# Macaron layer kernel: layer-norm figures split differently between Vector and GpSimd, weight low parts all on Vector, shared-expert units spread again over the attention lead-in, chunk order of the carried-state matmuls, decay scan operand

A Trainium2 kernel in raw Bass, reviewed for correctness before it was run.

## The reference

~~~python
import numpy as np
import jax
import jax.numpy as jnp
def _softmax(x, axis=-1):
    return jax.nn.softmax(x, axis=axis)
def _gelu(x):
    return jax.nn.gelu(x, approximate=True)
def _silu(x):
    return jax.nn.silu(x)
def _sigmoid(x):
    return jax.nn.sigmoid(x)
def _layernorm(x, axis=-1, eps=1e-05):
    m = jnp.mean(x, axis=axis, keepdims=True)
    v = jnp.var(x, axis=axis, keepdims=True)
    return (x - m) / jnp.sqrt(v + eps)
def _scatter_add(tgt, idx, src, axis=0):
    return tgt.at[idx].add(src)
def _segment_sum(src, seg, n):
    return jax.ops.segment_sum(src, seg, n)
kernel_name = 'mk_macaron_d1_jaxref_r8_869317'
def setup_inputs(seed: int=0):
    np.random.seed(seed)
    _w = jnp.asarray
    def _L0_attn_setup():
        import math
        import jax, jax.numpy as jnp
        import numpy as np
        B, L, HID = (2, 256, 256)
        H = 16
        D = HID // H
        EPS = 1e-06
        ROPE_BASE = 10000.0
        BETA_MIN, BETA_MAX = (0.8, 0.9995)
        def _rope_cache(seq_len, dim):
            half = dim // 2
            inv_freq = 1.0 / ROPE_BASE ** (jnp.arange(half, dtype=jnp.float32) / float(half))
            t = jnp.arange(seq_len, dtype=jnp.float32)
            freqs = t[:, None] * inv_freq[None, :]
            return (jnp.cos(freqs), jnp.sin(freqs))
        def _apply_rope(x, cos, sin):
            half = x.shape[-1] // 2
            xe, xo = (x[..., :half], x[..., half:])
            c = cos[None, None]
            s = sin[None, None]
            return jnp.concatenate([xe * c - xo * s, xe * s + xo * c], axis=-1)
        def _deltanet(x, Wq, Wk, Wv, Wg, bg, Wo, bo):
            Bb, Ll, _ = x.shape
            split = lambda t: t.reshape(Bb, Ll, H, D).transpose(0, 2, 1, 3)
            q = split(x @ Wq)
            k = split(x @ Wk)
            v = split(x @ Wv)
            cos, sin = _rope_cache(Ll, D)
            q = _apply_rope(q, cos, sin)
            k = _apply_rope(k, cos, sin)
            beta = jax.nn.sigmoid(x @ Wg + bg)
            beta = jnp.clip(beta, BETA_MIN, BETA_MAX).transpose(0, 2, 1)
            phi_q = jax.nn.elu(q) + 1.0
            phi_k = jax.nn.elu(k) + 1.0
            pq = phi_q.transpose(2, 0, 1, 3)
            pk = phi_k.transpose(2, 0, 1, 3)
            vt = v.transpose(2, 0, 1, 3)
            bt = beta.transpose(2, 0, 1)
            S0 = jnp.zeros((Bb, H, D, D), jnp.float32)
            z0 = jnp.zeros((Bb, H, D), jnp.float32)
            def step(carry, inp):
                S, z = carry
                pq_t, pk_t, v_t, b_t = inp
                S = S * b_t[..., None, None] + pk_t[..., :, None] * v_t[..., None, :]
                z = z * b_t[..., None] + pk_t
                numer = jnp.einsum('bhd,bhde->bhe', pq_t, S)
                denom = jnp.sum(pq_t * z, axis=-1, keepdims=True) + EPS
                return ((S, z), numer / denom)
            (_, _), y = jax.lax.scan(step, (S0, z0), (pq, pk, vt, bt))
            y = y.transpose(1, 0, 2, 3).reshape(Bb, Ll, HID)
            return y @ Wo + bo
        key = jax.random.key(seed)
        ks = jax.random.split(key, 6)
        sc = 1.0 / math.sqrt(HID)
        return {'x': jax.random.normal(ks[0], (B, L, HID), jnp.float32), 'Wq': jax.random.normal(ks[1], (HID, HID), jnp.float32) * sc, 'Wk': jax.random.normal(ks[2], (HID, HID), jnp.float32) * sc, 'Wv': jax.random.normal(ks[3], (HID, HID), jnp.float32) * sc, 'Wg': jax.random.normal(ks[4], (HID, H), jnp.float32) * sc, 'bg': jnp.full((H,), math.log(0.98 / (1.0 - 0.98)), jnp.float32), 'Wo': jax.random.normal(ks[5], (HID, HID), jnp.float32) * sc, 'bo': jnp.zeros((HID,), jnp.float32)}
    _L0_attn_in = _L0_attn_setup()
    def _L0_ffn_setup():
        import jax, jax.numpy as jnp
        import numpy as np
        B, L, D = (2, 128, 256)
        E, K = (8, 2)
        H, HS = (176, 352)
        key = jax.random.key(seed)
        ks = jax.random.split(key, 9)
        s = 0.02
        return {'x': jax.random.normal(ks[0], (B, L, D), dtype=jnp.float32), 'gate_w': jax.random.normal(ks[1], (E, D), dtype=jnp.float32) * s, 'w_gate': jax.random.normal(ks[2], (E, D, H), dtype=jnp.float32) * s, 'w_up': jax.random.normal(ks[3], (E, D, H), dtype=jnp.float32) * s, 'w_down': jax.random.normal(ks[4], (E, H, D), dtype=jnp.float32) * s, 'shgate_w': jax.random.normal(ks[5], (D,), dtype=jnp.float32) * s, 'shw_gate': jax.random.normal(ks[6], (D, HS), dtype=jnp.float32) * s, 'shw_up': jax.random.normal(ks[7], (D, HS), dtype=jnp.float32) * s, 'shw_down': jax.random.normal(ks[8], (HS, D), dtype=jnp.float32) * s}
    _L0_ffn_in = _L0_ffn_setup()
    _d = {'L0_attn_x': _L0_attn_in['x'], 'L0_attn_Wq': _L0_attn_in['Wq'], 'L0_attn_Wk': _L0_attn_in['Wk'], 'L0_attn_Wv': _L0_attn_in['Wv'], 'L0_attn_Wg': _L0_attn_in['Wg'], 'L0_attn_bg': _L0_attn_in['bg'], 'L0_attn_Wo': _L0_attn_in['Wo'], 'L0_attn_bo': _L0_attn_in['bo'], 'L0_ffn_gate_w': _L0_ffn_in['gate_w'], 'L0_ffn_w_gate': _L0_ffn_in['w_gate'], 'L0_ffn_w_up': _L0_ffn_in['w_up'], 'L0_ffn_w_down': _L0_ffn_in['w_down'], 'L0_ffn_shgate_w': _L0_ffn_in['shgate_w'], 'L0_ffn_shw_gate': _L0_ffn_in['shw_gate'], 'L0_ffn_shw_up': _L0_ffn_in['shw_up'], 'L0_ffn_shw_down': _L0_ffn_in['shw_down']}
    _x0 = _d['L0_attn_x']
    _d['L0_attn_x'] = jax.random.normal(jax.random.fold_in(jax.random.key(seed), 1), (4, 1024, 256), dtype=_x0.dtype)
    del _x0
    return _d
def reference(L0_attn_x, L0_attn_Wq, L0_attn_Wk, L0_attn_Wv, L0_attn_Wg, L0_attn_bg, L0_attn_Wo, L0_attn_bo, L0_ffn_gate_w, L0_ffn_w_gate, L0_ffn_w_up, L0_ffn_w_down, L0_ffn_shgate_w, L0_ffn_shw_gate, L0_ffn_shw_up, L0_ffn_shw_down):
    def _L0_attn_ref(x, Wq, Wk, Wv, Wg, bg, Wo, bo):
        import math
        import jax, jax.numpy as jnp
        import numpy as np
        B, L, HID = (2, 256, 256)
        H = 16
        D = HID // H
        EPS = 1e-06
        ROPE_BASE = 10000.0
        BETA_MIN, BETA_MAX = (0.8, 0.9995)
        def _rope_cache(seq_len, dim):
            half = dim // 2
            inv_freq = 1.0 / ROPE_BASE ** (jnp.arange(half, dtype=jnp.float32) / float(half))
            t = jnp.arange(seq_len, dtype=jnp.float32)
            freqs = t[:, None] * inv_freq[None, :]
            return (jnp.cos(freqs), jnp.sin(freqs))
        def _apply_rope(x, cos, sin):
            half = x.shape[-1] // 2
            xe, xo = (x[..., :half], x[..., half:])
            c = cos[None, None]
            s = sin[None, None]
            return jnp.concatenate([xe * c - xo * s, xe * s + xo * c], axis=-1)
        def _deltanet(x, Wq, Wk, Wv, Wg, bg, Wo, bo):
            Bb, Ll, _ = x.shape
            split = lambda t: t.reshape(Bb, Ll, H, D).transpose(0, 2, 1, 3)
            q = split(x @ Wq)
            k = split(x @ Wk)
            v = split(x @ Wv)
            cos, sin = _rope_cache(Ll, D)
            q = _apply_rope(q, cos, sin)
            k = _apply_rope(k, cos, sin)
            beta = jax.nn.sigmoid(x @ Wg + bg)
            beta = jnp.clip(beta, BETA_MIN, BETA_MAX).transpose(0, 2, 1)
            phi_q = jax.nn.elu(q) + 1.0
            phi_k = jax.nn.elu(k) + 1.0
            pq = phi_q.transpose(2, 0, 1, 3)
            pk = phi_k.transpose(2, 0, 1, 3)
            vt = v.transpose(2, 0, 1, 3)
            bt = beta.transpose(2, 0, 1)
            S0 = jnp.zeros((Bb, H, D, D), jnp.float32)
            z0 = jnp.zeros((Bb, H, D), jnp.float32)
            def step(carry, inp):
                S, z = carry
                pq_t, pk_t, v_t, b_t = inp
                S = S * b_t[..., None, None] + pk_t[..., :, None] * v_t[..., None, :]
                z = z * b_t[..., None] + pk_t
                numer = jnp.einsum('bhd,bhde->bhe', pq_t, S)
                denom = jnp.sum(pq_t * z, axis=-1, keepdims=True) + EPS
                return ((S, z), numer / denom)
            (_, _), y = jax.lax.scan(step, (S0, z0), (pq, pk, vt, bt))
            y = y.transpose(1, 0, 2, 3).reshape(Bb, Ll, HID)
            return y @ Wo + bo
        return _deltanet(x, Wq, Wk, Wv, Wg, bg, Wo, bo)
    def _L0_ffn_ref(x, gate_w, w_gate, w_up, w_down, shgate_w, shw_gate, shw_up, shw_down):
        import jax, jax.numpy as jnp
        import numpy as np
        B, L, D = (2, 128, 256)
        E, K = (8, 2)
        H, HS = (176, 352)
        b, l, d = x.shape
        xf = x.reshape(-1, d)
        logits = jnp.einsum('td,ed->te', xf.astype(jnp.float32), gate_w)
        probs = jax.nn.softmax(logits.astype(jnp.float32), axis=-1)
        weights, indices = jax.lax.top_k(probs, K)
        weights = (weights / weights.sum(-1, keepdims=True)).astype(x.dtype)
        onehot = jax.nn.one_hot(indices, E, dtype=x.dtype)
        combine = jnp.einsum('tk,tke->te', weights, onehot)
        g = jnp.einsum('td,edh->teh', xf, w_gate)
        u = jnp.einsum('td,edh->teh', xf, w_up)
        h = jax.nn.silu(g) * u
        out = jnp.einsum('teh,ehd,te->td', h.astype(jnp.float32), w_down.astype(jnp.float32), combine.astype(jnp.float32))
        sgate = jax.nn.sigmoid(xf @ shgate_w)[:, None]
        sh = jax.nn.silu(xf @ shw_gate) * (xf @ shw_up) @ shw_down
        out = out + (sgate * sh).astype(jnp.float32)
        return out.astype(x.dtype).reshape(b, l, d)
    x = L0_attn_x
    x = x + 0.5 * _L0_ffn_ref(_layernorm(x, axis=-1), L0_ffn_gate_w, L0_ffn_w_gate, L0_ffn_w_up, L0_ffn_w_down, L0_ffn_shgate_w, L0_ffn_shw_gate, L0_ffn_shw_up, L0_ffn_shw_down)
    x = x + _L0_attn_ref(_layernorm(x, axis=-1), L0_attn_Wq, L0_attn_Wk, L0_attn_Wv, L0_attn_Wg, L0_attn_bg, L0_attn_Wo, L0_attn_bo)
    x = x + 0.5 * _L0_ffn_ref(_layernorm(x, axis=-1), L0_ffn_gate_w, L0_ffn_w_gate, L0_ffn_w_up, L0_ffn_w_down, L0_ffn_shgate_w, L0_ffn_shw_gate, L0_ffn_shw_up, L0_ffn_shw_down)
    return x
_drawn_inputs = setup_inputs
def setup_inputs(seed=0):
    import zlib
    import numpy as np
    out = dict(_drawn_inputs(seed))
    spreads = {'L0_attn_bg': (3.891820192337036, 0.2), 'L0_attn_bo': (0.0, 0.1)}
    factors = {'L0_attn_Wq': 3.128,
     'L0_attn_Wg': 2.952,
     'L0_ffn_gate_w': 6.897,
     'L0_ffn_w_gate': 6.031,
     'L0_ffn_w_up': 5.977,
     'L0_ffn_w_down': 5.959,
     'L0_ffn_shgate_w': 8.0,
     'L0_ffn_shw_gate': 5.836,
     'L0_ffn_shw_up': 5.763,
     'L0_ffn_shw_down': 5.757}
    for name, (base, spread) in spreads.items():
        noise = np.random.default_rng([zlib.crc32(name.encode()), seed]).standard_normal(out[name].shape)
        drawn = base * np.exp(spread * noise) if base else spread * noise
        out[name] = jnp.asarray(drawn.astype(out[name].dtype))
    for name, factor in factors.items():
        out[name] = (out[name] * factor).astype(out[name].dtype)
    return out
~~~

## The kernel before

This version passed the check below.

Parts that the change does not touch are left out, as marked.

~~~python
import concourse.bass as bass
from concourse import mybir
from collections import namedtuple
from contextlib import ExitStack
import numpy as np
F32 = mybir.dt.float32
F32R = mybir.dt.float32r
U32 = mybir.dt.uint32
I32 = mybir.dt.int32
BF16 = mybir.dt.bfloat16
ALU = mybir.AluOpType
ACT = mybir.ActivationFunctionType
AX = mybir.AxisListType
B, L, D = 4, 1024, 256
HEADS, DH = 16, 16
E, HE, HS = 8, 176, 352
P = 128
KD = D // P
GT = 4
GN = GT * P
NT = B * L // P
NG = NT // GT
CB = L // P
NR = E + 2
VW = DH + 2
QKV = 3 * D
CG = 32
LN_EPS, DEN_EPS = 1e-5, 1e-6
BETA_MIN, BETA_MAX = 0.8, 0.9995
SLOTS = 2 * NT + E - 1
ROWS = B * L + P
XW = D + 3
YROWS = 2 * B * L + 2 * P * SLOTS
HALF = GN // 2
HJ = (P, P, HS - 2 * P)
REST = HE - P
DUP = 64
ROUND = 12582912.0
C_ID = 0
C_IOTA = C_ID + P
C_HALF = C_IOTA + SLOTS + 1
C_RESET = C_HALF + GT
C_BASE = C_RESET + E * (GT + 1)
C_FIRST = C_BASE + E
C_CAUSAL = C_FIRST
C_ONES = C_CAUSAL + P
C_BLOCK = C_ONES + P
C_ROPE = C_BLOCK + 2 * VW
C_PAR = C_ROPE + CB * 16
C_TOK = C_PAR + 2
C_OWN = C_TOK + NT
C_EXP = C_OWN + GT
C_ROW = C_EXP + 2 * P
C_ALL = C_ROW + E
# ... lines 55 to 80 left out
def pads():
# ... lines 82 to 85 left out
    return c
def bc(ap, axis, n):
    v = ap.unsqueeze(axis)
    s = list(v.shape)
# ... lines 90 to 93 left out
RINGS = {"feed": dict(T=(0, 1, 2), GU=(3, 4, 5), PY=(6, 7)),
         "experts": dict(T=(0, 1, 2, 3, 4), G=(5, 6, 7)),
         "attend": dict(QK=(5,), V=(6,), T=(7,), O=(4,), W=(0,), D=(1,), B=(2,), R=(3,))}
AHEAD = 2
LAG = 2
SLOT_OF = ((0, 1, 2, 3, 4, 0, 1, 2), (0, 2, 1, 3, 0, 2, 1, 4))
A_SLOT = (0, 2)
XN_OF = {"F": (0, 1, 2), "A": (0,), "R": (1, 3), "U": (0, 0, 2, 0, 0, 2, 2, 2)}
SUMS_FIRST = (5, 6, 7)
XGD, YSD = 6, 4
def getr(table, key):
    return table.setdefault(key, [])
class Plan:
    def __init__(self):
        self.steps, self.at, self.norms = [], {}, []
        self.uses, self.fulls = [0] * 8, [0] * 8
        self.turn = {}
# ... lines 111 to 190 left out
    def down(self):
# ... lines 192 to 195 left out
        if j == 2:
            self.add("shared_add", f, g, hf, m)
    def flush(self):
        while self.pending:
            self.down()
# ... lines 201 to 240 left out
    def xg(self, f, j):
        self.take(("xg", f, j))
        self.add("expert_x", f, j)
    def stage(self):
        def prepare(k):
            self.add("split", k)
# ... lines 247 to 279 left out
    def attention(self, fill):
# ... lines 281 to 325 left out
        put(end, 32, again[1][0])
        self.end = [((0, 2.1, 2.2, 2.3), self.later(NG - 2)[11:]), ((-1, 2, 2.05, 6.7, 6.8, 9, 10, 10.1, 10.5, 13.5, 13.7, 16, 16.5, 17, 17.5), self.later(NG - 1))]
        self.end += [((3, 3.5), again[1][1:])]
        self.end += [((at, at + 2, at + 3), again[g]) for g, at in ((2, 11), (3, 19), (7, 24), (4, 26), (5, 31), (6, 40))]
        fill = list(fill)
        for n in range(-12, NT + 2):
            if n == -2:
                for s in fill:
                    s()
                fill = []
                self.flush()
                self.phase = "attend"
            for _ in range(2 if n < -6 else 1):
                if fill:
                    fill.pop(0)()
            self.chunk(n, begin.get(n, []), early.get(n, []), late.get(n, []), end.get(n, []))
    def beta(self, r, g):
        self.take(("beta", g))
        self.add("beta", r, g)
    def decay(self, g):
        self.take(("decay", g))
        self.add("decay", g)
    def chunk(self, n, begin, early, late, end):
# ... lines 349 to 363 left out
            self.add("mask", n, 1)
            self.take(("o", n), "O")
            self.add("carry", n, 0)
        if 0 <= n - 2 < NT:
            self.take(("wo_turn", n - 2), "W")
            self.add("wo_turn", n - 2)
            if here:
                self.add("carry", n, 1)
        if turn:
            self.take(("turn", n + 1), "V")
            self.add("turn", n + 1)
        if here and n < 2:
            self.add("carry", n, 1)
        for s in early:
            s()
        if here:
            self.add("values", n, 0)
            if n % CB != CB - 1:
# ... lines 382 to 412 left out
NP = 2 + E + E + KD
def run(plan, parts):
    for name, a in plan.steps:
        if name in parts:
            parts[name](*a)
def build(nc, x_d, wq_d, wk_d, wv_d, wg_d, bg_d, wo_d, bo_d, gw_d, eg_d, eu_d, ed_d, sgw_d, sg_d, su_d, sd_d, c_d, pad_d, xs_d, y_d, out_d):
# ... lines 419 to 421 left out
    with ctx:
        def sb(name, shape, dt=F32):
            return ctx.enter_context(nc.sbuf_tensor(name, shape, dt))
        def sem(name):
            return ctx.enter_context(nc.semaphore(name))
        X = sb("X", [P, NT, D])
        CN = sb("CN", [P, C_ALL])
        SGU = [sb(f"SGU{k}", [P, 2, KD, HS], F32R) for k in "hl"]
        SD = sb("SD", [P, 3, D])
        EGU = [sb(f"EGU{k}", [P, E, KD, 2 * HE], F32R) for k in "hl"]
        ED = [sb(f"ED{k}", [P, E, D], F32R) for k in "hl"]
        ER = sb("ER", [P, E, D], F32R)
        WP = [sb(f"WP{k}", [P, KD, QKV], F32R) for k in "hl"]
        WO = sb("WO", [P, KD, D])
        WR = sb("WR", [P, KD, CG])
        WG = sb("WG", [P, KD, CG])
        BO = sb("BO", [P, D])
        HBG = sb("HBG", [P, 1])
        ST = sb("ST", [P, GT, 6])
        MV = sb("MV", [P, 2, GT, 2])
        SUMA = sb("SUMA", [P, GT])
        NMA = sb("NMA", [P, 2, GT])
        VARA = sb("VARA", [P, 2, GT])
        VE = sb("VE", [P, GT])
        NM = sb("NM", [P, GT])
        RS = sb("RS", [P, GT])
        NB = sb("NB", [P, GT])
        SUMR = sb("SUMR", [P, GT])
        NMR = sb("NMR", [P, 2, GT])
        VARR = sb("VARR", [P, 2, GT])
        RSR = sb("RSR", [P, NT])
        NBR = sb("NBR", [P, NT])
        LG = sb("LG", [P, GT, NR])
        TOP = sb("TOP", [P, GT, 8])
        IDX = sb("IDX", [P, GT, 8], U32)
        TOPI = sb("TOPI", [P, 2, GT])
        GAP = sb("GAP", [P, GT])
        SGC = sb("SGC", [P, NT])
        POSU = sb("POSU", [P, 2, NT], U32)
        POS = sb("POS", [P, 2, GT])
        EID = sb("EID", [1, SLOTS], I32)
        ROWI = sb("ROWI", [1, SLOTS], I32)
        PADI = sb("PADI", [1, E], I32)
        EIDB = sb("EIDB", [P, SLOTS])
        OFFS = sb("OFFS", [P, SLOTS])
        SECOND = sb("SECOND", [P, 2])
        DEST = sb("DEST", [P, SLOTS], U32)
        SLOTW = 2 * KD * GN
        ZN = 5 * SLOTW
        ZH = ZN + 3 * GT * XW
        ZT = ZH + 1408
        ZR = ZT + 1472
        ZS = ZR + 464
        SIZE = ZS + 2 * QKV
        with nc.sbuf_tensor("MEMR", [P, SIZE], F32R) as MEMR:
            pass
        MEM = sb("MEM", [P, SIZE])
# ... lines 479 to 487 left out
        XT = [[part(KD * GN, F32R).rearrange("p (k n) -> p k n", k=KD) for _ in range(2)] for _ in range(5)]
        part = zone(ZN, ZH)
        XN = [part(GT * XW).rearrange("p (c d) -> p c d", c=GT) for _ in range(3)]
        part = zone(ZH, ZT)
        HU = [part(HALF) for _ in range(3)]
        TH = [part(HALF) for _ in range(2)]
        part = zone(ZS, SIZE)
        STG = [part(QKV) for _ in range(2)]
        part = zone(ZT, ZR)
        CMPE = part(SLOTS * (E - 1)).rearrange("p (j e) -> p j e", e=E - 1)
        CNT, TILES, CUM, SHIFT = (part(E) for _ in range(4))
        DIFF = part(E - 1)
        LINE = part(SLOTS)[0:1]
        UNUSED = part(SLOTS)
        part = zone(ZR, ZS)
        HOT = part(2 * GT * E).rearrange("p (k t e) -> p k t e", k=2, e=E)
        TMP = part(2 * GT * E).rearrange("p (k t e) -> p k t e", k=2, e=E)
        MEMB, RUN = (part(E * (GT + 1)).rearrange("p (e t) -> p e t", e=E) for _ in range(2))
        LT = part(P)
        SQR = part(D // 2).bitcast(BF16)
        part = zone(ZN, ZR)
        XG = [part(XW) for _ in range(XGD)]
        YS = [part(D) for _ in range(YSD)]
        TE = [part(HE) for _ in range(2)]
        H = [part(2 * P) for _ in range(2)]
        WT = part(SLOTS)
        XGR, HTR = ([[part(D, F32R).rearrange("p (k t) -> p k t", k=2) for _ in range(2)] for _ in range(2)] for _ in range(2))
        part = zone(3 * SLOTW, ZN)
        RC, RT = part(2 * D), part(2 * D)
        QK = [part(2 * D) for _ in range(2)]
        VA = [part(HEADS * VW).rearrange("p (h d) -> p h d", d=VW) for _ in range(3)]
        YG = [part(2 * D).rearrange("p (k d) -> p k d", k=2) for _ in range(2)]
# ... lines 520 to 522 left out
        SQ = part(D // 2).bitcast(BF16)
        part = zone(ZT, ZR)
        QT, KT = ([part(2 * P).rearrange("p (a t) -> p a t", a=2) for _ in range(2)] for _ in range(2))
        BT, DP = part(P), part(P)
        EN = part(GT)
        IDEC = [part(GT * HEADS).rearrange("p (c h) -> p c h", c=GT) for _ in range(2)]
        PT = [part(2 * GT).rearrange("p (a c) -> p a c", a=2) for _ in range(2)]
        DN, RD = part(HEADS), part(HEADS)
        part = zone(ZH - GT * XW, ZH)
        QM = [part(4 * P).rearrange("p (a o t) -> p a o t", a=2, o=2) for _ in range(2)]
        part = zone(ZS, SIZE)
        OS = part(4 * P)
        XTR = part(KD * GN).rearrange("p (k n) -> p k n", k=KD)
        SQ0 = XTR[:, 0, 0:D // 2].bitcast(BF16)
        part = zone(SLOTW, 2 * SLOTW)
        AM = [part(8 * P).rearrange("p (b i t) -> p b i t", b=2, i=4) for _ in range(2)]
        part = zone(ZH, ZT)
        U = [part(4 * VW).rearrange("p (a n) -> p a n", a=2) for _ in range(2)]
        DS = part(4 * VW).rearrange("p (a n) -> p a n", a=2)
        Y = part(D).rearrange("p (h d) -> p h d", d=DH)
        YT = part(D).rearrange("p (k t) -> p k t", k=KD)
        part = zone(ZT - D // 2, ZT)
        SQS = part(D // 2).bitcast(BF16)
        PSA = ctx.enter_context(nc.psum_tensor("PSA", [P, 8 * 512], F32))
        PS = [PSA[:, k * 512:(k + 1) * 512] for k in range(8)]
        SCORES = PSA[:, 0:4 * 512].rearrange("p (b i t) -> p b i t", b=4, i=4)
# ... lines 549 to 564 left out
        s_prep, s_clear = sem("router_cleared"), sem("rest_cleared")
        s_var, s_pow, s_rstd, s_xn, s_xh = sem("var"), sem("pow"), sem("rstd"), sem("xn"), sem("xt_high")
        s_sct = [[sem(f"xn{k}_placed_{h}") for h in range(2)] for k in range(4)]
        s_padr, s_padw = sem("pads_ready"), sem("pads_written")
        s_gap, s_e2, s_hot = sem("gap"), sem("weights_tanh"), sem("members")
        s_th, s_dn, s_sd = sem("gate_silu"), sem("down_done"), sem("down_loaded")
        s_half = sem("half_carried")
        s_sgc, s_bt = sem("shared_gate"), sem("beta")
        s_asm, s_anm, s_asq = sem("tile_sum"), sem("tile_mean"), sem("tile_variance")
        s_nm, s_sq, s_row = sem("row_mean"), sem("row_variance"), sem("row_numbers")
        s_pos, s_eid, s_dest = sem("rows_ready"), sem("slots_ready"), sem("destinations")
        s_fetch = [sem(f"fetch{k}_done") for k in range(XGD)]
        s_xgh, s_te, s_hth, s_pads = sem("expert_x_high"), sem("expert_silu"), sem("expert_h_high"), sem("pads_cleared")
# ... lines 578 to 622 left out
        assert len(pieces) == NP
        def targets(W, which):
            if which < 2:
                return [w[:, which].rearrange("p k n -> p (k n)") for w in W]
# ... lines 627 to 636 left out
        for k, (ld, _) in enumerate(pieces):
            staged[k % 2] += 16 * len(ld)
            arrive.append(staged[k % 2])
        def high_by(k):
            return sum(splits[:k])
        def low_by(k):
            return sum(splits[k % 2:k + 1:2])
        DVE_PIECES = (0, 1)
        def low_engine(k, i):
            return "dve" if k in DVE_PIECES or pieces[k][1][i][3] is ER else "pool"
        def stored(r, k):
            return 16 * GT * sum(n.kind in "FR" and n.xn == k for n in norms[:r])
        first_unit = min(i for i, k in enumerate(units) if k[1] == 1)
        def f_end(f):
            return 1 + max(i for i, n in enumerate(norms) if n.kind in "FR" and n.f == f)
        norm_f = {(n.f, n.g): i for i, n in enumerate(norms) if n.kind in "FU"}
        norm_a = {n.g: i for i, n in enumerate(norms) if n.kind == "A"}
        def routed(r):
            return sum(n.kind in "FR" for n in norms[:r])
        def figures(r):
            return sum(n.kind != "U" for n in norms[:r])
        def highs(r):
# ... lines 659 to 667 left out
        def _(sp):
            for c in range(GT):
                sp.dma_start(X[:, c:c + 1, :], xt_view[:, c:c + 1, :]).then_inc(s_first[c], 16)
            sp.dma_start(CN[:, 0:C_FIRST], c_d[:, 0:C_FIRST]).then_inc(s_const, 16)
            def load(k):
                if k >= 2:
                    sp.wait_ge(s_wlo[k % 2], low_by(k - 2))
                stage = STG[k % 2]
                for rows, a, b, t, src in pieces[k][0]:
# ... lines 677 to 688 left out
                if k == 1:
                    sp.dma_start(CN[:, C_FIRST:C_ALL], c_d[:, C_FIRST:C_ALL]).then_inc(s_tables, 16)
                if k == NP - 1:
                    sp.dma_start(BO[:, :], bo_d.rearrange("(a n) -> a n", a=1).broadcast_to([P, D])).then_inc(s_bo, 16)
# ... lines 693 to 722 left out
            def store(g, hf):
# ... lines 724 to 727 left out
                tiles = slice(g * GT + 2 * hf, g * GT + 2 * hf + 2)
                sp.dma_start(ot_view[:, tiles, :], X[:, tiles, :]).then_inc(s_store, 16)
            run(plan, {"load": load, "slots": slots, "fetch": fetch, "collect": collect, "store": store})
            sp.wait_ge(s_store, 32 * NG)
        @block.gpsimd
        def _(pool):
            pool.wait_ge(s_prep, 3)
            with nc.allow_non_contiguous_dma("router columns"):
                for k in range(KD):
                    pool.dma_start(WR[:, k, 0:E], gw_d[:, k * P:(k + 1) * P].rearrange("e p -> p e")).then_inc(s_small, 16)
                    pool.dma_start(WR[:, k, E:E + 1], sgw_d[k * P:(k + 1) * P].rearrange("(p a) -> p a", a=1)).then_inc(s_small, 16)
                    pool.dma_start(WG[:, k, 0:HEADS], wg_d[k * P:(k + 1) * P, :]).then_inc(s_gates, 16)
                for c in range(GT):
                    pool.dma_start(HBG[CG * c:CG * c + HEADS, :], bg_d.rearrange("(p a) -> p a", a=1)).then_inc(s_gates, 16)
            nc.gpsimd.memset(ER[:, :, :].bitcast(F32), 0.0).then_inc(s_clear, 1)
            pool.wait_ge(s_const, 16)
            def split(k):
                stage = STG[k % 2]
                for i, (rows, a, b, W, which) in enumerate(pieces[k][1]):
                    if low_engine(k, i) != "pool":
                        continue
                    hi, lo = targets(W, which)
                    pool.wait_ge(s_whi, high_by(k) + i + 1)
                    nc.gpsimd.tensor_tensor(lo, stage[0:rows, a:b], hi.bitcast(F32), ALU.subtract).then_inc(s_wlo[k % 2], 1)
            def stats(r):
                n = norms[r]
                if n.kind == "R":
                    pool.wait_ge(s_sq, GT * (n.g + 1))
                    tiles = slice(n.g * GT, (n.g + 1) * GT)
                    rs, nb, var, mean, sign = RSR[:, tiles], NBR[:, tiles], VARR[:, n.g % 2, :], NMR[:, n.g % 2, :], 16.0
                elif n.kind == "A":
                    pool.wait_ge(s_asq, GT * (n.g + 1))
                    rs, nb, var, mean, sign = RS[:, :], NB[:, :], VARA[:, n.g % 2, :], NMA[:, n.g % 2, :], 16.0
                else:
                    pool.wait_ge(s_var, r + 1)
                    rs, nb, var, mean, sign = RS[:, :], NB[:, :], MV[:, n.g % 2, :, 1], MV[:, n.g % 2, :, 0], -1.0
                if n.kind != "R":
                    prev = [i for i in range(r) if norms[i].kind in "FA"]
                    if prev:
                        pool.wait_ge(s_xn, prev[-1] + 1)
                if figures(r) > 0:
                    pool.wait_ge(s_rstd, figures(r))
                nc.gpsimd.tensor_scalar(NM[:, :], mean, sign, None, ALU.mult)
                nc.gpsimd.tensor_scalar(VE[:, :], var, LN_EPS, None, ALU.add).then_inc(s_pow, 1)
                pool.wait_ge(s_pow, 2 * figures(r) + 1)
                nc.gpsimd.tensor_tensor(rs, VE[:, :], CN[:, C_HALF:C_HALF + GT], ALU.pow).then_inc(s_pow, 1)
                pool.wait_ge(s_pow, 2 * figures(r) + 2)
                nc.gpsimd.tensor_tensor(nb, NM[:, :], rs, ALU.mult).then_inc(s_rstd, 1)
            def bias(i):
                if i == 0:
                    pool.wait_ge(s_bo, 16)
                if i % GT == 0:
                    pool.wait_ge(s_xn, norm_a[i // GT] + 1)
                nc.gpsimd.tensor_tensor(X[:, i, :], X[:, i, :], BO[:, :], ALU.add).then_inc(s_boa, 1)
            def place(r):
                n = norms[r]
                q = n.f * NG + n.g
                pool.wait_ge(s_e2, q + 1)
                nc.gpsimd.tensor_copy(XN[n.xn][:, :, D], CN[:, C_TOK + n.g * GT:C_TOK + (n.g + 1) * GT]).then_inc(s_row, 1)
                pool.wait_ge(s_row, q + 1)
                pool.wait_ge(s_pos, q + 1)
            def scatter(r, c):
                n = norms[r]
                for k in range(2):
                    i = n.g * GT + c
                    pool.indirect_dma_start(out=xs_d, out_offset=bass.IndirectOffsetOnAxis(ap=POSU[:, k, i:i + 1], axis=0),
                                            in_=XN[n.xn][:, c, :], in_offset=None).then_inc(s_sct[n.xn][c // 2], 16)
            def expert_start(f):
                for k in range(4):
                    for h in range(2):
                        if stored(f_end(f), k) > 0:
                            pool.wait_ge(s_sct[k][h], stored(f_end(f), k))
                pool.wait_ge(s_dn, plan.units_by[f])
                for k in range(2):
                    h = nc.gpsimd.memset(H[k][:, :], 0.0)
                h.then_inc(s_pads, 1)
            def expert_down(f, j):
                taken(pool, ("y", f, j))
                pool.wait_ge(s_dest, f * SLOTS + j + 1)
                pool.indirect_dma_start(out=y_d[f], out_offset=bass.IndirectOffsetOnAxis(ap=DEST[:, j:j + 1], axis=0),
                                        in_=YS[j % YSD], in_offset=None).then_inc(s_ys[j % YSD], 16)
            def sum_(f, g, k):
                if k == 0 and g == 1 - f:
                    for q in range(YSD):
# ... lines 812 to 818 left out
                pool.dma_start(X[:, g * GT:(g + 1) * GT, :], src, accum_op=ALU.add).then_inc(s_sum[k][g], 16)
            def attend_start():
                for k in range(3):
                    h = nc.gpsimd.memset(VA[k][:, :, :], 1.0)
                h.then_inc(s_start, 1)
            def proj(n):
                taken(pool, ("qk", n))
                nc.gpsimd.tensor_tensor(RC, RC, RT, ALU.add).then_inc(s_ro, 1)
            def scale_v(n):
                va = VA[n % 3]
# ... lines 829 to 832 left out
                nc.gpsimd.tensor_tensor(va[:, :, 0:DH], va[:, :, 0:DH], bc(idec, 2, DH), ALU.mult)
                nc.gpsimd.tensor_copy(va[:, :, DH], idec).then_inc(s_va, 1)
            def state(n):
                taken(pool, ("ds", n))
                u = U[n % 2]
                if n % CB == 0:
                    nc.gpsimd.tensor_tensor(u, DS, block2, ALU.mult).then_inc(s_u, 1)
                else:
                    g, c = (n - 1) // GT, (n - 1) % GT
                    nc.gpsimd.tensor_tensor(u, U[(n - 1) % 2], bc(PT[g % 2][:, :, c], 2, 2 * VW), ALU.mult)
                    nc.gpsimd.tensor_tensor(DS, DS, block2, ALU.mult).then_inc(s_dsm, 1)
                    pool.wait_ge(s_dsm, n // CB * (CB - 2) + n % CB)
                    nc.gpsimd.tensor_tensor(u, u, DS, ALU.add).then_inc(s_u, 1)
            run(plan, {"split": split, "stats": stats, "bias": bias, "place": place, "scatter": scatter, "expert_start": expert_start, "expert_down": expert_down, "sum": sum_, "attend_start": attend_start,
                       "proj": proj, "scale_v": scale_v, "state": state})
        @block.scalar
        def _(act):
            a = nc.scalar.activation
            def split(k):
                act.wait_ge(s_stage[k % 2], arrive[k])
                if k == 2 + E:
                    act.wait_ge(s_clear, 1)
                for rows, x, y, W, which in pieces[k][1]:
                    a(targets(W, which)[0], STG[k % 2][0:rows, x:y], ACT.Copy).then_inc(s_whi, 1)
            def scale(r, half):
                n = norms[r]
                if half == 0:
                    if n.kind != "U":
                        act.wait_ge(s_rstd, figures(r) + 1)
                    if n.kind == "U" and n.xn == 2:
                        act.wait_ge(s_sc, 4 * NT)
# ... lines 864 to 902 left out
            def weights(r):
# ... lines 904 to 908 left out
                act.wait_ge(s_e2, q + 1)
                a(SGC[:, n.g * GT:(n.g + 1) * GT], SGC[:, n.g * GT:(n.g + 1) * GT], ACT.Copy, scale=0.25, bias=0.25).then_inc(s_sgc, 1)
            def tile_sum(g, c):
                if g > 0:
# ... lines 913 to 918 left out
            def tile_mean(g, c):
                act.wait_ge(s_asm, g * GT + c + 1)
                a(NMA[:, g % 2, c:c + 1], SUMA[:, c:c + 1], ACT.Copy, scale=-1.0 / (16 * D)).then_inc(s_anm, 1)
            def tile_variance(g, c):
                act.wait_ge(s_anm, g * GT + c + 1)
                if g + c > 0:
                    act.wait_ge(s_asq, g * GT + c)
                a(SQ0 if g < 3 else SQ, X[:, g * GT + c, :], ACT.Square, bias=NMA[:, g % 2, c:c + 1], scale=1.0 / 16, accum_out=VARA[:, g % 2, c:c + 1]).then_inc(s_asq, 1)
            def row_mean(g, c):
                taken(act, ("wo", g * GT + c))
                a(NMR[:, g % 2, c:c + 1], SUMR[:, c:c + 1], ACT.Copy, scale=-1.0 / (16 * D)).then_inc(s_nm, 1)
            def row_variance(g, c):
                act.wait_ge(s_nm, g * GT + c + 1)
                if g + c > 0:
                    act.wait_ge(s_sq, g * GT + c)
                a(SQR, X[:, g * GT + c, :], ACT.Square, bias=NMR[:, g % 2, c:c + 1], scale=1.0 / 16, accum_out=VARR[:, g % 2, c:c + 1]).then_inc(s_sq, 1)
            def gate_up(f, g, slot, hf, j, m):
                h = HJ[j]
# ... lines 937 to 940 left out
            def expert_x(f, j):
                t = ready(act, ("xg", f, j))
                if j == 0:
                    act.wait_ge(s_dn, plan.units_by[f])
                if j >= 2:
                    ready(act, ("g", f, j - 2))
# ... lines 947 to 952 left out
            def expert_turn(f, j):
# ... lines 954 to 956 left out
                a(HTR[j % 2][0][:, :, :], t[:, 0:D].rearrange("p (k t) -> p k t", k=2), ACT.Copy).then_inc(s_hth, 1)
            def expert_down(f, j):
                t = ready(act, ("y", f, j))
                q = len(range(j % YSD, j, YSD)) + f * len(range(j % YSD, SLOTS, YSD))
# ... lines 961 to 964 left out
            def beta_tanh(g):
# ... lines 966 to 968 left out
                else:
                    act.wait_ge(s_dp, g)
                a(BT, t[:, 0:P], ACT.Tanh, bias=HBG[:, 0:1], scale=0.5).then_inc(free(("beta", g)), 1)
                taken(act, ("beta", g))
                a(BT, BT, ACT.Copy, scale=0.5, bias=0.5).then_inc(s_bt, 1)
            def proj(n):
                t = ready(act, ("v", n))
# ... lines 976 to 1018 left out
        def _(dve):
# ... lines 1020 to 1022 left out
            v.memset(HBG[:, :], 0.0).then_inc(s_prep, 1)
            def settle():
                dve.drain()
            def split(k):
                stage = STG[k % 2]
                for i, (rows, a, b, W, which) in enumerate(pieces[k][1]):
                    if low_engine(k, i) != "dve":
                        continue
                    hi, lo = targets(W, which)
                    dve.wait_ge(s_whi, high_by(k) + i + 1)
                    v.tensor_tensor(lo, stage[0:rows, a:b], hi.bitcast(F32), ALU.subtract).then_inc(s_wlo[k % 2], 1)
            def stats(r):
                n = norms[r]
                if n.kind != "F":
# ... lines 1037 to 1039 left out
                    dve.wait_ge(s_x[n.g], 16)
                for c in range(GT):
                    if r == 0:
                        dve.wait_ge(s_first[c], 16)
                    v.bn_stats(ST[:, c, :], X[:, n.g * GT + c, :])
                settle()
                if r >= 2:
                    dve.wait_ge(s_rstd, r - 1)
                for c in range(GT):
                    last = v.bn_aggr(MV[:, n.g % 2, c, :], ST[:, c, :])
                last.then_inc(s_var, 1)
            def xt_low(r, k):
                n = norms[r]
                dve.wait_ge(s_xh, highs(r) * KD + k + 1)
                t = PS[at["xt", r, k].bank]
                v.tensor_tensor(XT[n.slot][1][:, k, :], t[:, :], XT[n.slot][0][:, k, :].bitcast(F32), ALU.subtract).then_inc(free(("xt", r, k)), 1)
            def top(r):
                n = norms[r]
# ... lines 1058 to 1062 left out
                settle()
                v.tensor_tensor(GAP[:, :], TOP[:, :, 1], TOP[:, :, 0], ALU.subtract).then_inc(s_gap, 1)
                for c in range(GT):
                    v.max_index(IDX[:, c, :], TOP[:, c, :], LG[:, c, 0:E])
            def members(r):
# ... lines 1068 to 1077 left out
                v.tensor_tensor_scan(RUN.rearrange("p e t -> p (e t)"), CN[:, C_RESET:C_BASE], MEMB.rearrange("p e t -> p (e t)"), 0.0,
                                     ALU.mult, ALU.add).then_inc(s_hot, 1)
            def gate_up(f, g, slot, hf, j, m):
                h = HJ[j]
# ... lines 1082 to 1085 left out
                if m == first_unit:
                    ready(dve, ("wo", NT - 1))
                v.tensor_tensor(HU[m % 3][0:h, :], t[0:h, HALF:2 * HALF], TH[m % 2][0:h, :], ALU.mult).then_inc(free(("gu", f, g, hf, j)), 1)
            def shared_add(f, g, hf, m):
                i = g * GT + 2 * hf
# ... lines 1091 to 1094 left out
                if hf == 0:
                    dve.wait_ge(s_sgc, f * NG + g + 1)
                settle()
                for c in range(2):
                    last = v.scalar_tensor_tensor(X[:, i + c, :], t[:, c * D:(c + 1) * D], SGC[:, i + c:i + c + 1], X[:, i + c, :], ALU.mult, ALU.add)
                last.then_inc(free(("py", f, g, hf)), 1)
            def place(r):
                n = norms[r]
                tiles = slice(n.g * GT, (n.g + 1) * GT)
                t = ready(dve, ("rank", r))[:, 0:GT * E].rearrange("p (e t) -> p t e", e=E)
                v.tensor_tensor(TMP, HOT, bc(t, 1, 2), ALU.mult).then_inc(free(("rank", r)), 1)
                settle()
                v.tensor_reduce(POS[:, :, :], TMP, AX.X, ALU.add)
                settle()
                v.tensor_copy(POSU[:, :, tiles], POS[:, :, :]).then_inc(s_pos, 1)
            def slots(f):
                t = ready(dve, ("count", f))
                v.tensor_scalar(PADI[:, :], t[0:1, 0:E], 1.0, None, ALU.add)
                v.tensor_tensor(CNT, t[:, 0:E], CN[:, C_ROW:C_ROW + E], ALU.subtract).then_inc(free(("count", f)), 1)
                settle()
                v.tensor_scalar(TILES, CNT, 63.5, 1.0 / P, ALU.add, ALU.mult)
# ... lines 1116 to 1139 left out
                settle()
                v.tensor_scalar(ROWI[:, :], LINE, float(E * ROWS // P), float(P), ALU.min, ALU.mult).then_inc(s_eid, 1)
            def expert_x(f, j):
                dve.wait_ge(s_xgh, f * SLOTS + j + 1)
                t = PS[at["xg", f, j].bank]
                v.tensor_tensor(XGR[j % 2][1][:, :, :], t[:, 0:D].rearrange("p (k t) -> p k t", k=KD), XGR[j % 2][0][:, :, :].bitcast(F32),
                                ALU.subtract).then_inc(free(("xg", f, j)), 1)
                g = XG[j % XGD]
                second = SECOND[:, j % 2:j % 2 + 1]
# ... lines 1149 to 1152 left out
            def expert_up(f, j):
# ... lines 1154 to 1161 left out
                v.scalar_tensor_tensor(h[:, P:2 * P].rearrange("p (a n) -> p a n", a=2)[:, :, 0:REST], bc(t[:, HE + P:2 * HE], 1, 2), 0.5,
                                       bc(TE[j % 2][:, P:HE], 1, 2), ALU.mult, ALU.mult).then_inc(free(("g", f, j)), 1)
            def expert_turn(f, j):
                dve.wait_ge(s_hth, f * SLOTS + j + 1)
                t = PS[at["ht", f, j].bank]
                v.tensor_tensor(HTR[j % 2][1][:, :, :], t[:, 0:D].rearrange("p (k t) -> p k t", k=2), HTR[j % 2][0][:, :, :].bitcast(F32),
                                ALU.subtract).then_inc(free(("ht", f, j)), 1)
            def combine(i):
                dve.wait_ge(s_yg[i % 2], 16 * (i // 2 + 1))
# ... lines 1171 to 1173 left out
                last.then_inc(s_cmb, 1)
            def attend_start():
                dve.wait_ge(s_gates, 16 * (KD + GT))
                v.tensor_scalar(HBG[:, :], HBG[:, :], 0.5, None, ALU.mult).then_inc(s_hbg, 1)
            def beta_decay(g):
                dve.wait_ge(s_bt, g + 1)
                v.tensor_scalar(BT, BT, BETA_MIN, BETA_MAX, ALU.max, ALU.min)
                settle()
                v.tensor_tensor_scan(DP, BT, BT, 1.0, ALU.mult, ALU.min)
                settle()
                v.tensor_scalar(EN, CN[:, C_OWN:C_OWN + GT], DP[:, P - 1:P], None, ALU.mult).then_inc(s_dp, 1)
            def decay_copy(g):
                t = ready(dve, ("decay", g))
                if g >= 2:
                    dve.wait_ge(s_u, states(GT * (g - 1) + 1))
# ... lines 1189 to 1192 left out
            def proj(n):
# ... lines 1194 to 1203 left out
                v.scalar_tensor_tensor(rt[:, :, 0, :], t[:, :, 1, :], -1.0, sin, ALU.mult, ALU.mult)
                v.tensor_tensor(rt[:, :, 1, :], t[:, :, 0, :], sin, ALU.mult).then_inc(free(("qk", n)), 1)
            def phi(n):
                dve.wait_ge(s_ex, n + 1)
# ... lines 1208 to 1210 left out
            def mask(n, h):
                dve.wait_ge(s_sc, 4 * n + 4)
                if n >= 1:
                    dve.wait_ge(s_av, 2 * n + h - 1)
                v.tensor_tensor(AM[h], SCORES[:, 2 * h:2 * h + 2], bc(bc(causal, 1, 4), 1, 2), ALU.mult).then_inc(s_mask, 1)
            def attend(n):
                g, c = n // GT, n % GT
# ... lines 1218 to 1221 left out
                settle()
                v.tensor_tensor(Y, o[:, :, 0:DH], bc(RD, 2, DH), ALU.mult).then_inc(free(("back", n)), 1)
            def wo_add(n):
                t = ready(dve, ("wo", n))
                dve.wait_ge(s_boa, n + 1)
                v.scalar_tensor_tensor(X[:, n, :], t[:, 0:D], 1.0, X[:, n, :], ALU.mult, ALU.add, accum_out=SUMR[:, n % GT:n % GT + 1]).then_inc(free(("wo", n)), 1)
            run(plan, {"split": split, "stats": stats, "xt_low": xt_low, "top": top, "members": members, "gate_up": gate_up,
                       "shared_add": shared_add, "place": place, "slots": slots, "expert_x": expert_x, "expert_up": expert_up,
# ... lines 1230 to 1232 left out
        def _(pe):
            mm = nc.tensor.matmul
            PASSES = ((0, 0), (0, 1), (1, 0))
            def split_done(k):
                pe.wait_ge(s_wlo[k % 2], low_by(k))
            def xt(r, k):
                t = fresh(pe, ("xt", r, k))
# ... lines 1240 to 1326 left out
            def expert_turn(f, j):
# ... lines 1328 to 1331 left out
                last.then_inc(full(("ht", f, j)), 1)
            def expert_down(f, j):
                e = ids[f, j]
                t = fresh(pe, ("y", f, j))
# ... lines 1336 to 1340 left out
                mm(o, ht[0][0:DUP + REST, 1, :], ER[0:DUP + REST, bass.ds(e, 1), :], start=False, stop=False)
                mm(o, ht[1][0:DUP + REST, 1, :], ER[0:DUP + REST, bass.ds(e, 1), :], start=False, stop=True).then_inc(full(("y", f, j)), 1)
            def beta(r, g):
                t = fresh(pe, ("beta", g))
# ... lines 1345 to 1396 left out
            def state(n):
# ... lines 1398 to 1405 left out
                last.then_inc(full(("ds", n)), 1)
            def carry(n, h):
                if n % CB == 0:
                    if h == 0:
# ... lines 1410 to 1415 left out
                else:
                    pe.wait_ge(s_half, states(n))
                for a in range(2):
                    for j in range(4):
# ... lines 1420 to 1423 left out
                if h == 0:
                    last.then_inc(s_half, 1)
            def values(n, h):
                t = PS[at["o", n].bank]
# ... lines 1428 to 1467 left out
_INS = ["L0_attn_x", "L0_attn_Wq", "L0_attn_Wk", "L0_attn_Wv", "L0_attn_Wg", "L0_attn_bg", "L0_attn_Wo", "L0_attn_bo",
        "L0_ffn_gate_w", "L0_ffn_w_gate", "L0_ffn_w_up", "L0_ffn_w_down", "L0_ffn_shgate_w", "L0_ffn_shw_gate",
        "L0_ffn_shw_up", "L0_ffn_shw_down"]
def kernel(**inputs):
# ... lines 1472 to 1475 left out
    for name in _INS:
        a = np.ascontiguousarray(inputs[name])
        arrays[f"in_{name}"] = a
        args.append(nc.dram_tensor(f"in_{name}", a.shape, mybir.dt.from_np(a.dtype), kind="ExternalInput").ap())
    c = constants()
    arrays["in_constants"] = c
    args.append(nc.dram_tensor("in_constants", c.shape, F32, kind="ExternalInput").ap())
    c = pads()
    arrays["in_pads"] = c
    args.append(nc.dram_tensor("in_pads", c.shape, F32, kind="ExternalInput").ap())
    args.append(nc.dram_tensor("expert_in", (E * ROWS + P, XW), F32).ap())
    args.append([nc.dram_tensor(f"expert_out{f}", (YROWS, D), F32).ap() for f in range(2)])
    args.append(nc.dram_tensor("out", (B, L, D), F32, kind="ExternalOutput").ap())
# ... lines 1489 to 1492 left out
~~~

## The change

The change evens out engine load. GpSimd gives up the low-part subtraction of the split weights, and for the first norm also the negated mean and the epsilon add. Vector does both, with `NM` and `VE` double-buffered.
The remaining shared-expert units are placed in the attention lead-in by an explicit `FILL` table and flushed one chunk earlier. The second half of the carried-state matmuls now always follows the turn of the next chunk.
The decay product keeps its value but uses a zero column as the second scan operand in place of `BT` itself.

~~~diff
--- before.py
+++ after.py
@@ -100,8 +100,9 @@
 A_SLOT = (0, 2)
 XN_OF = {"F": (0, 1, 2), "A": (0,), "R": (1, 3), "U": (0, 0, 2, 0, 0, 2, 2, 2)}
 SUMS_FIRST = (5, 6, 7)
 XGD, YSD = 6, 4
+FILL = {-12: 2, -11: 1, -9: 2, -7: 2, -6: 1, -5: 2, -4: 2}
 def getr(table, key):
     return table.setdefault(key, [])
 class Plan:
     def __init__(self):
@@ -328,17 +329,15 @@
         self.end += [((3, 3.5), again[1][1:])]
         self.end += [((at, at + 2, at + 3), again[g]) for g, at in ((2, 11), (3, 19), (7, 24), (4, 26), (5, 31), (6, 40))]
         fill = list(fill)
         for n in range(-12, NT + 2):
+            if n == -3:
+                self.flush()
             if n == -2:
-                for s in fill:
-                    s()
-                fill = []
-                self.flush()
+                assert not fill
                 self.phase = "attend"
-            for _ in range(2 if n < -6 else 1):
-                if fill:
-                    fill.pop(0)()
+            for _ in range(FILL.get(n, 0)):
+                fill.pop(0)()
             self.chunk(n, begin.get(n, []), early.get(n, []), late.get(n, []), end.get(n, []))
     def beta(self, r, g):
         self.take(("beta", g))
         self.add("beta", r, g)
@@ -366,14 +365,12 @@
             self.add("carry", n, 0)
         if 0 <= n - 2 < NT:
             self.take(("wo_turn", n - 2), "W")
             self.add("wo_turn", n - 2)
-            if here:
-                self.add("carry", n, 1)
         if turn:
             self.take(("turn", n + 1), "V")
             self.add("turn", n + 1)
-        if here and n < 2:
+        if here:
             self.add("carry", n, 1)
         for s in early:
             s()
         if here:
@@ -437,14 +434,14 @@
         WG = sb("WG", [P, KD, CG])
         BO = sb("BO", [P, D])
         HBG = sb("HBG", [P, 1])
         ST = sb("ST", [P, GT, 6])
-        MV = sb("MV", [P, 2, GT, 2])
+        MV = sb("MV", [P, GT, 2])
         SUMA = sb("SUMA", [P, GT])
         NMA = sb("NMA", [P, 2, GT])
         VARA = sb("VARA", [P, 2, GT])
-        VE = sb("VE", [P, GT])
-        NM = sb("NM", [P, GT])
+        VE = sb("VE", [P, 2, GT])
+        NM = sb("NM", [P, 2, GT])
         RS = sb("RS", [P, GT])
         NB = sb("NB", [P, GT])
         SUMR = sb("SUMR", [P, GT])
         NMR = sb("NMR", [P, 2, GT])
@@ -567,9 +564,9 @@
         s_sct = [[sem(f"xn{k}_placed_{h}") for h in range(2)] for k in range(4)]
         s_padr, s_padw = sem("pads_ready"), sem("pads_written")
         s_gap, s_e2, s_hot = sem("gap"), sem("weights_tanh"), sem("members")
         s_th, s_dn, s_sd = sem("gate_silu"), sem("down_done"), sem("down_loaded")
-        s_half = sem("half_carried")
+        s_half, s_eps = sem("half_carried"), sem("eps_added")
         s_sgc, s_bt = sem("shared_gate"), sem("beta")
         s_asm, s_anm, s_asq = sem("tile_sum"), sem("tile_mean"), sem("tile_variance")
         s_nm, s_sq, s_row = sem("row_mean"), sem("row_variance"), sem("row_numbers")
         s_pos, s_eid, s_dest = sem("rows_ready"), sem("slots_ready"), sem("destinations")
@@ -640,11 +637,8 @@
         def high_by(k):
             return sum(splits[:k])
         def low_by(k):
             return sum(splits[k % 2:k + 1:2])
-        DVE_PIECES = (0, 1)
-        def low_engine(k, i):
-            return "dve" if k in DVE_PIECES or pieces[k][1][i][3] is ER else "pool"
         def stored(r, k):
             return 16 * GT * sum(n.kind in "FR" and n.xn == k for n in norms[:r])
         first_unit = min(i for i, k in enumerate(units) if k[1] == 1)
         def f_end(f):
@@ -740,40 +734,33 @@
                 for c in range(GT):
                     pool.dma_start(HBG[CG * c:CG * c + HEADS, :], bg_d.rearrange("(p a) -> p a", a=1)).then_inc(s_gates, 16)
             nc.gpsimd.memset(ER[:, :, :].bitcast(F32), 0.0).then_inc(s_clear, 1)
             pool.wait_ge(s_const, 16)
-            def split(k):
-                stage = STG[k % 2]
-                for i, (rows, a, b, W, which) in enumerate(pieces[k][1]):
-                    if low_engine(k, i) != "pool":
-                        continue
-                    hi, lo = targets(W, which)
-                    pool.wait_ge(s_whi, high_by(k) + i + 1)
-                    nc.gpsimd.tensor_tensor(lo, stage[0:rows, a:b], hi.bitcast(F32), ALU.subtract).then_inc(s_wlo[k % 2], 1)
             def stats(r):
                 n = norms[r]
+                rs, nb, h = RS[:, :], NB[:, :], n.g % 2
                 if n.kind == "R":
                     pool.wait_ge(s_sq, GT * (n.g + 1))
                     tiles = slice(n.g * GT, (n.g + 1) * GT)
-                    rs, nb, var, mean, sign = RSR[:, tiles], NBR[:, tiles], VARR[:, n.g % 2, :], NMR[:, n.g % 2, :], 16.0
+                    rs, nb, var, mean = RSR[:, tiles], NBR[:, tiles], VARR[:, h, :], NMR[:, h, :]
                 elif n.kind == "A":
                     pool.wait_ge(s_asq, GT * (n.g + 1))
-                    rs, nb, var, mean, sign = RS[:, :], NB[:, :], VARA[:, n.g % 2, :], NMA[:, n.g % 2, :], 16.0
+                    var, mean = VARA[:, h, :], NMA[:, h, :]
                 else:
                     pool.wait_ge(s_var, r + 1)
-                    rs, nb, var, mean, sign = RS[:, :], NB[:, :], MV[:, n.g % 2, :, 1], MV[:, n.g % 2, :, 0], -1.0
                 if n.kind != "R":
                     prev = [i for i in range(r) if norms[i].kind in "FA"]
                     if prev:
                         pool.wait_ge(s_xn, prev[-1] + 1)
-                if figures(r) > 0:
-                    pool.wait_ge(s_rstd, figures(r))
-                nc.gpsimd.tensor_scalar(NM[:, :], mean, sign, None, ALU.mult)
-                nc.gpsimd.tensor_scalar(VE[:, :], var, LN_EPS, None, ALU.add).then_inc(s_pow, 1)
-                pool.wait_ge(s_pow, 2 * figures(r) + 1)
-                nc.gpsimd.tensor_tensor(rs, VE[:, :], CN[:, C_HALF:C_HALF + GT], ALU.pow).then_inc(s_pow, 1)
-                pool.wait_ge(s_pow, 2 * figures(r) + 2)
-                nc.gpsimd.tensor_tensor(nb, NM[:, :], rs, ALU.mult).then_inc(s_rstd, 1)
+                if n.kind != "F":
+                    if figures(r) > 0:
+                        pool.wait_ge(s_rstd, figures(r))
+                    nc.gpsimd.tensor_scalar(NM[:, h, :], mean, 16.0, None, ALU.mult)
+                    nc.gpsimd.tensor_scalar(VE[:, h, :], var, LN_EPS, None, ALU.add).then_inc(s_eps, 1)
+                    pool.wait_ge(s_eps, figures(r) - NG + 1)
+                nc.gpsimd.tensor_tensor(rs, VE[:, h, :], CN[:, C_HALF:C_HALF + GT], ALU.pow).then_inc(s_pow, 1)
+                pool.wait_ge(s_pow, figures(r) + 1)
+                nc.gpsimd.tensor_tensor(nb, NM[:, h, :], rs, ALU.mult).then_inc(s_rstd, 1)
             def bias(i):
                 if i == 0:
                     pool.wait_ge(s_bo, 16)
                 if i % GT == 0:
@@ -842,9 +829,9 @@
                     nc.gpsimd.tensor_tensor(u, U[(n - 1) % 2], bc(PT[g % 2][:, :, c], 2, 2 * VW), ALU.mult)
                     nc.gpsimd.tensor_tensor(DS, DS, block2, ALU.mult).then_inc(s_dsm, 1)
                     pool.wait_ge(s_dsm, n // CB * (CB - 2) + n % CB)
                     nc.gpsimd.tensor_tensor(u, u, DS, ALU.add).then_inc(s_u, 1)
-            run(plan, {"split": split, "stats": stats, "bias": bias, "place": place, "scatter": scatter, "expert_start": expert_start, "expert_down": expert_down, "sum": sum_, "attend_start": attend_start,
+            run(plan, {"stats": stats, "bias": bias, "place": place, "scatter": scatter, "expert_start": expert_start, "expert_down": expert_down, "sum": sum_, "attend_start": attend_start,
                        "proj": proj, "scale_v": scale_v, "state": state})
         @block.scalar
         def _(act):
             a = nc.scalar.activation
@@ -1025,10 +1012,8 @@
                 dve.drain()
             def split(k):
                 stage = STG[k % 2]
                 for i, (rows, a, b, W, which) in enumerate(pieces[k][1]):
-                    if low_engine(k, i) != "dve":
-                        continue
                     hi, lo = targets(W, which)
                     dve.wait_ge(s_whi, high_by(k) + i + 1)
                     v.tensor_tensor(lo, stage[0:rows, a:b], hi.bitcast(F32), ALU.subtract).then_inc(s_wlo[k % 2], 1)
             def stats(r):
@@ -1042,13 +1027,15 @@
                     if r == 0:
                         dve.wait_ge(s_first[c], 16)
                     v.bn_stats(ST[:, c, :], X[:, n.g * GT + c, :])
                 settle()
+                for c in range(GT):
+                    v.bn_aggr(MV[:, c, :], ST[:, c, :])
+                settle()
                 if r >= 2:
                     dve.wait_ge(s_rstd, r - 1)
-                for c in range(GT):
-                    last = v.bn_aggr(MV[:, n.g % 2, c, :], ST[:, c, :])
-                last.then_inc(s_var, 1)
+                v.tensor_scalar(NM[:, n.g % 2, :], MV[:, :, 0], -1.0, None, ALU.mult)
+                v.tensor_scalar(VE[:, n.g % 2, :], MV[:, :, 1], LN_EPS, None, ALU.add).then_inc(s_var, 1)
             def xt_low(r, k):
                 n = norms[r]
                 dve.wait_ge(s_xh, highs(r) * KD + k + 1)
                 t = PS[at["xt", r, k].bank]
@@ -1178,9 +1165,9 @@
             def beta_decay(g):
                 dve.wait_ge(s_bt, g + 1)
                 v.tensor_scalar(BT, BT, BETA_MIN, BETA_MAX, ALU.max, ALU.min)
                 settle()
-                v.tensor_tensor_scan(DP, BT, BT, 1.0, ALU.mult, ALU.min)
+                v.tensor_tensor_scan(DP, BT, bc(CN[:, C_RESET:C_RESET + 1], 1, P)[:, :, 0], 1.0, ALU.mult, ALU.add)
                 settle()
                 v.tensor_scalar(EN, CN[:, C_OWN:C_OWN + GT], DP[:, P - 1:P], None, ALU.mult).then_inc(s_dp, 1)
             def decay_copy(g):
                 t = ready(dve, ("decay", g))
~~~

## The check

The check is the build for the chip, then a run in the instruction-level simulator with its race detector on. The run must end, and the outputs must be finite and agree with the reference within bounds. The ways it can end:

A. it passes
B. a data race: two accesses to the same memory (SBUF, PSUM or DRAM) that nothing orders, a PSUM bank conflict among them
C. a semaphore race: a wait that different increments can meet, or an increment or clear that is not ordered with a wait and can change what the wait sees
D. deadlock or hang: instructions wait on each other for ever, whether the build finds the cycle, the simulator stops, or the run times out
E. NaN or inf turns up in an output or on the way
F. wrong values: finite, but they differ from the reference by more than the check allows
G. a read of memory that was never written or still holds another tile's data, or an access out of bounds
H. the build refuses the kernel: no space, an operand or instruction that the hardware rules do not allow, or a check of the builder such as low-precision accumulation
I. the chip stops the program with an error

## The review, before the run

**Norm figures, kind F.** Vector writes `NM[:, n.g % 2, :]` and `VE[:, n.g % 2, :]`, and GpSimd reads the same half after `pool.wait_ge(s_var, r + 1)`. The increment sits on the later of the two writes, the pattern the old `last.then_inc` used.
- Reuse: trip r overwrites the half of trip r-2 after `dve.wait_ge(s_rstd, r - 1)`. The increment that reaches r-1 is the `nb` product of trip r-2, the last reader. Safe.
- `MV` is now single, but only Vector touches it. A drain separates `bn_aggr` from the two `tensor_scalar` reads, and another drain precedes the next `bn_aggr`.
- F no longer waits on `s_rstd` in GpSimd. `RS` and `NB` are still protected: GpSimd waits for `s_xn` of the previous norm, and ScalarE's `scale` for that norm had waited for `s_rstd`.

**Norm figures, kinds A and R.** The old `s_var, r + 1` wait only works if the eight F norms are entries 0 to 7, so `figures(r) - NG` starts at 0.
- `s_eps` gets one increment per A or R figure, and the wait asks for `figures(r) - NG + 1`. This matches.
- `s_pow` now gets one increment per figure, and the wait asks for `figures(r) + 1`. This matches.
- Both are raised and awaited by GpSimd alone.
- A's first write to `NM` or `VE` follows GpSimd's `s_var` 8 wait, so it is ordered after Vector's writes.
- `mean` and `var` are undefined for F but unused there.

**Weight split.** Every low part now increments `s_wlo[k % 2]` from one engine. The count per piece is unchanged, so `low_by` holds for the loads and for `split_done`.
- Vector waits for `s_whi` of the same piece. ScalarE's part of that plan step depends only on the load and on `s_clear`. The load depends on piece k-2. No cycle.
- `STG` is overlaid later by `XTR`, `OS` and `SQ0`. Vector's expert steps follow its splits and feed the engines that write there, so the order carries over.

**Carry order.** `carry(n, 1)` now follows `turn(n + 1)` for all n. Chunk 1 already ran this way, and a chunk without a turn keeps its order. The turn's consumer should write the other parity of `QT`, `KT` and `QM`. Bank 4 stays open while banks 0 and 6 are written, as before. `s_half` is unaffected.

**Fill.** The table sums to 2+1+2+2+1+2+2 = 12. The old code popped two per chunk from -12 to -7, also 12, which fits two groups of six units. The list construction is not shown; any other length stops the build at `pop` or at `assert not fill`.
- The last units now come at n = -4. Group 7's input lies in XT slot 2, which attention group 1 takes over.
- The first projection seems to belong at n = -2, so group 1's transposes should come after -4. If they do, PE program order protects the slot.
- `HU` is overlaid by `U`, `DS`, `Y` and `YT`, which are first written from n = 0 on, after the flush at -3.

**Scan.** The old form was min(BT·s, BT), a running product since s ≤ 1. The new one is BT·s + c with c = `CN[:, C_RESET]`. The `members` scan multiplies its state by this table to restart each expert, so its first column should be 0. The result is then the same. The broadcast is [P,1] to [P,P,1] to [P,P] with step 0, which matches `BT`. The column lies in the part loaded under `s_const`.

**Space.** `MV` shrinks by 32 bytes per partition; `VE` and `NM` grow by 16 each. One semaphore is added.

Least trusted: the `FILL` table, both its exact length and the overlap of its group 7 units with attention group 1's slot.

A 0.74, B 0.06, C 0.02, D 0.04, E 0.01, F 0.05, G 0.01, H 0.06, I 0.01
Forecast: A

## The result

The version passed the check. It also gave the right result on a Trainium2 chip.

## Which parts matter

Each of these was run through the same check:

- the change without its part at lines 644 to 763 (from `DVE_PIECES = (0, 1)`) of the kernel before: was refused by the build ("IndexError: too many indices for AP: access pattern is 3-dimensional, but 4 were indexed /   line 729, in build: @block.gpsimd /   line 844, in _: run(plan, {"stats": stats, "bias": bias, "place": place, "scatter": scatter, "expert_start": expert_start, "expert_down": expert_down, "sum": sum_, "attend_start": attend_start,")

## Why

It passed the check and gave the right result on the chip. One run with a part left out is shown. It decides a shape coupling and nothing else; the rest below is read from the code and agrees with the pass.

**The `MV` coupling.** `MV` shrank to `[P, GT, 2]`. Without the part at lines 644 to 763, GpSimd still indexed `MV[:, n.g % 2, :, 1]`, and the build refused it: "access pattern is 3-dimensional, but 4 were indexed". So the two parts must go together. The refusal came first, so it says nothing about the semaphores of that mix.

**`NM` and `VE` across engines.** For an F norm Vector writes half `n.g % 2`, and the second write carries `s_var`. GpSimd reads after `pool.wait_ge(s_var, r + 1)`. Vector writes the half of trip r-2 again only after `dve.wait_ge(s_rstd, r - 1)`, and the increment that meets it is on the `nb` product, the last reader. With single `NM` and `VE` and this same wait, trip r could have overwritten figures that trip r-1 was still reading (not run).

**`RS` and `NB`.** F no longer waits for `s_rstd` in GpSimd. It does wait for `s_xn` of the previous F or A norm. ScalarE's `scale` waits `act.wait_ge(s_rstd, figures(r) + 1)` in its first half. The line that raises `s_xn` is left out; if it follows that wait on ScalarE, as the names suggest, the order survives through ScalarE.

**Counts.** `s_pow` used to rise twice per figure and now rises once; its wait is `figures(r) + 1`. `s_eps` rises once per A or R figure, and its wait subtracts `NG` = 32 / 4 = 8. That offset needs all eight F norms first. The wait `s_var, r + 1` already needs this, because only F trips raise `s_var`, and it stood in the earlier version that passed. Keeping the old `2 * figures(r) + 2` in the `s_pow` wait would have left GpSimd waiting on its own next increment at the first figure (not run).

**Weight split.** Vector now raises every `s_wlo[k % 2]`, one increment per entry of a piece as before. `low_by` is a sum of entries and does not depend on the engine.

**Fill.** The table sums to 2 + 1 + 2 + 2 + 1 + 2 + 2 = 12. An entry too few would stop the build at `assert not fill`, and one too many at `fill.pop(0)` on an empty list. The build passed, so the list holds exactly 12. The last two go in at n = -4, the flush follows before chunk -3, and the phase changes at -2.

**Carry.** The old code added `carry(n, 1)` at one place for n of 2 and above and at another for n below 2; the new code adds it at one place wherever `here` holds. It takes no bank, so the bank turns in the plan do not move. `carry(n, 0)`, which raises `s_half`, still comes first on the same in-order engine.

**Scan.** The old form was min(BT·s, BT) from s = 1; `BT` lies between 0.8 and 0.9995, so the min never changed the product. The new form adds the column at `C_RESET`. A 1 there would make every step BT·s + 1 and spoil the decay.

**Not settled.** No run isolates the fill, carry, scan or `s_eps` parts. Which units the last fills are, and how close they come to whatever takes over their XT slot, lies in lines left out. No timing is shown.

## On a chip

The chip run gave the right result, so no open point showed there. One point to read for on a chip is whether Vector's `tensor_scalar` reads of `MV` see what `bn_aggr` just wrote: the Trainium skill's page "VectorE: DVE Perf Modes" measured stale same-engine reads between consecutive Vector instructions with no semaphore. Here the code puts an explicit drain, `settle()`, between the two.

## The review in hindsight

The forecast of A was right. The deciding step was counting: `s_pow` once per figure, `s_eps` offset by `NG`, the `s_rstd, r - 1` wait against the two halves of `NM` and `VE`, and the path to `RS` through `s_xn`. The fill sum of 12 was also counted, and the build's own `assert not fill` confirmed the length that the review could not see.

One step was weaker than it sounds: "its first column should be 0", inferred from the `members` scan. That scan starts from `0.0`, so its first column multiplies zero and could hold any finite value without harm there. The shown use therefore did not force column `C_RESET` to be 0; the pass is the evidence for it. The review's conclusion stood, but the line that fills the constant table is what would have closed it.

## What to carry to other kernels

When a step moves from one engine to another, recount each semaphore it raised: here a counter that rose twice per figure became two counters with different offsets, and each wait had to change with it. When a wait is dropped, find the longer path that still orders the buffer, as `s_xn` does for `RS`. When a tensor loses a dimension, find every index into it on every engine; the build refused the one run where an old index remained.
